# A change to a kernel

A Trainium2 kernel in raw Bass. Each change is traced through the code before it is run; then its result is given, and at the end why.

## The inputs

From the reference program:

~~~python
kernel_name = 'mk_flamingo_gated_d1_seqx_r4_4a05f3'
~~~

The reference program's inputs, by name, type and shape:

~~~text
x: float32 [16, 100, 256]
ctx_1024: float32 [16, 361, 256]
g_xattn: float32 [1]
g_ffn: float32 [1]
L0_xattn_Wq: float32 [256, 256]
L0_xattn_bq: float32 [256]
L0_xattn_Wk: float32 [256, 256]
L0_xattn_bk: float32 [256]
L0_xattn_Wv: float32 [256, 256]
L0_xattn_bv: float32 [256]
L0_xattn_Wh: float32 [256, 256]
L0_xattn_bh: float32 [256]
L0_ffn_norm_w: float32 [256]
L0_ffn_w1: float32 [1024, 256]
L0_ffn_w3: float32 [1024, 256]
L0_ffn_w2: float32 [256, 1024]
L0_ffn_gate_w: float32 [8, 256]
L0_ffn_a1: float32 [8, 16, 256]
L0_ffn_b1: float32 [8, 1024, 16]
L0_ffn_a3: float32 [8, 16, 256]
L0_ffn_b3: float32 [8, 1024, 16]
L0_ffn_a2: float32 [8, 16, 1024]
L0_ffn_b2: float32 [8, 256, 16]
~~~

## The kernel

This version passes the check below. Parts that the changes do not touch are left out, as marked.

~~~python
from contextlib import ExitStack
import concourse.bass as bass
from concourse import mybir
ALU = mybir.AluOpType
ACT = mybir.ActivationFunctionType
F32 = mybir.dt.float32
F32R = mybir.dt.float32r
U32 = mybir.dt.uint32
I32 = mybir.dt.int32
AX = mybir.AxisListType
B, S, D = 16, 100, 256
T, TP = 361, 362
H, DH = 16, 16
KT = D // 128
NQ = 4
T0 = [0, 121, 241]
TW = [121, 120, 120]
NT = len(T0)
# ... lines 19 to 24 stand in the diff
ER = E_ * R
LN_EPS, RMS_EPS = 1e-5, 1e-6
def spread(ap, axis, n):
    return ap.broadcast_to([n if i == axis else w for i, w in enumerate(ap.shape)])
def program(nc, x, ctxT, g_x, g_f, wqT, bq, wkT, bk, wvT, bv, whT, bh,
            norm_w, w1T, w3T, w2T, agT, b1T, b3T, a2T, b2T, out):
    es = ExitStack()
# ... lines 32 to 38 stand in the diff
        ident = sb("ident", [128, 128])
        stats = sb("stats", [S, B, 6])
        mv = sb("mv", [S, B, 2])
        rv = sb("rv", [S, B])
        rstd = sb("rstd", [S, B])
        nmr = sb("nmr", [S, B])
# ... lines 45 to 65 left out
        tx = sb("tx", [S, 4, D])
        with ExitStack() as early:
            sb0 = lambda n, s, d=F32: early.enter_context(nc.sbuf_tensor(n, s, d))
            wq = sb0("wq", [128, KT, D])
            xn = sb0("xn", [S, 8, D])
            xnT = sb0("xnT", [128, KT, B * S])
            qn = sb0("qn", [128, 2, 2, 4, KT, S], F32R)
        shapes = (("w1", [128, KT, F]), ("w3", [128, KT, F]), ("b1s", [ER, F]), ("b3s", [ER, F]), ("a2", [128, FT, ER]),
                  ("ag", [128, KT, E_ + 2 * ER]), ("w2", [128, FT, D]))
        with ExitStack() as whole:
            w1, w3, b1s, b3s, a2 = [whole.enter_context(nc.sbuf_tensor(n, sh, F32)) for n, sh in shapes[0:5]]
            whole.enter_context(nc.sbuf_tensor("ag_gap", shapes[5][1], F32))
# ... lines 78 to 81 left out
        b2s = sb("b2s", [ER, D])
        mid = ExitStack()
        sba = lambda n, s, d=F32: mid.enter_context(nc.sbuf_tensor(n, s, d))
        wst = sba("wst", [128, 2, KT, D])
        wkv = sba("wkv", [128, 2, 2, KT, D], F32R)
        craw = sba("craw", [128, 2, KT, TP])
        cth = sba("cth", [128, 2, 2, KT, TP], F32R)
        KS, QS = [None] * 3, [None] * 3
        KS[1] = sba("KS1", [97, 4, KT, TP], F32R)
        QS[1] = sba("QS1", [97, 4, 2, KT, S], F32R)
        kn = sba("kn", [128, 2, 2, KT, TP], F32R)
        for n in (2, 0):
            KS[n] = sba(f"KS{n}", [97, 4, KT, TP], F32R)
            QS[n] = sba(f"QS{n}", [97, 4, 2, KT, S], F32R)
        va = sba("va", [121, 3, NT, H, VW])
        pt = sba("pt", [121, UN, CS])
        wh = sba("wh", [128, KT, D])
        bqs = sba("bqs", [128, KT])
        bks = sba("bks", [128, KT])
        bhs = sba("bhs", [S, D])
# ... lines 102 to 111 stand in the diff
        w2h = sb("w2h", [128, FT, D], F32R)
        tth, ttl, uth, utl, mk, wbT = [[None] * 2 for _ in range(6)]
        tth[0] = sb("tth0", [128, KT, CS], F32R)
        ttl[0] = sb("ttl0", [128, KT, CS], F32R)
        uTh = sb("uTh", [ER, 2, CS], F32R)
        uTl = sb("uTl", [ER, 2, CS], F32R)
        wbT[0] = sb("wbT0", [128, 2, CS])
# ... lines 119 to 131 left out
        with ExitStack() as half:
            zt = half.enter_context(nc.sbuf_tensor("zt", [ER, 2, CS], F32))
# ... lines 134 to 139 left out
        ps = [es.enter_context(nc.psum_tensor(f"bank{i}", [128, 512], F32)) for i in range(8)]
        pS, pT, pO, pP = ps[0:2], ps[2:5], ps[5], ps[6:8]
# ... lines 142 to 148 left out
        row_bank = lambda b, half: ps[0] if (b, half) == (B - 1, 1) else pP[(1, 0)[half]]
# ... lines 150 to 152 left out
        lo_half, hi_half = slice(0, F // 2), slice(F // 2, F)
        lo_f, hi_f = slice(0, FT // 2), slice(FT // 2, FT)
        pieces = [(ag[:], agx[:, 0], agx[:, 1])]
        for cs, fs in ((lo_half, lo_f), (hi_half, hi_f)):
            pieces += [(w1[:, :, cs], w1h[:, :, cs], w1l[:, :, cs]), (w3[:, :, cs], w3h[:, :, cs], w3l[:, :, cs]),
                       (b1s[:, cs], b1h[:, cs], b1l[:, cs]), (b3s[:, cs], b3h[:, cs], b3l[:, cs]),
# ... lines 159 to 165 stand in the diff
        m = {n: sem("s_" + n) for n in names}
        QD = 6 * 16
        kst = [[sem(f"s_kst{i}_{g}") for g in range(4)] for i in range(3)]
        klst = [[sem(f"s_klst{i}_{g}") for g in range(4)] for i in range(3)]
        q_first = sem("s_q_first")
        x_half = sem("s_x_half")
# ... lines 172 to 181 left out
        def wait(eng, name, value):
            s = m[name] if isinstance(name, str) else name
            if isinstance(value, int) and value <= 0:
                return
            eng.wait_ge(s, value)
        STEPS = range(-2, B + 2)
        has_k = lambda i: 0 <= i + 2 < B
# ... lines 189 to 191 left out
        has_o = lambda i: 0 <= i - 1 < B
        has_y = lambda i: 0 <= i - 1 <= B
        @block.sync
        def _(sp):
            def x_load(c):
                sp.dma_start(xs[:, 4 * c:4 * c + 4, :], x[4 * c:4 * c + 4].rearrange("b s d -> s b d")).then_inc(x_in[c], 16)
            sp.dma_start(xs[:, 0:2, :], x[0:2].rearrange("b s d -> s b d")).then_inc(x_in[0], 16)
            sp.dma_start(wq[:], wqT).then_inc(m["wq_in"], 16)
            sp.dma_start(bqs[:], bq).then_inc(m["wq_in"], 16)
            x_load(1)
            sp.wait_ge(ctx_in[0], 16)
            x_load(2)
            x_load(3)
            sp.wait_ge(m["ones"], 1)
            for n in range(1, 3):
                sp.dma_start(KS[n][96:97].rearrange("o g j t -> o (g j t)").bitcast(F32),
                             KS[0][96:97].rearrange("o g j t -> o (g j t)").bitcast(F32)).then_inc(ones_in, 16)
            def k_stack(b, g):
                for row in (0, 32):
                    sp.dma_start(KS[b % 3][row:row + 32, g, :, :].rearrange("p j t -> p (j t)").bitcast(F32),
                                 kn[32 * g:32 * g + 32, b % 2, 0, :, :].rearrange("p j t -> p (j t)").bitcast(F32)).then_inc(kst[b % 3][g], 16)
            def body(i):
                if i == -2:
                    for hl in range(2):
                        sp.wait_ge(m[("q_h", "q_l")[hl]], KT)
                        sp.dma_start(q_dram[hl, :, 0, 0:KT * S], qn[:, 0, hl, 0].rearrange("p j s -> p (j s)").bitcast(F32)).then_inc(q_first, 16)
                    sp.wait_ge(m["act_kh"], KT)
                    k_stack(0, 0)
                    sp.wait_ge(m["zero"], 3)
                    sp.wait_ge(q_first, 32)
                    src = q_dram[0].rearrange("(g o p) c s -> o p g c s", g=4, o=2)
                    for row in (0, 64):
                        for odd in range(2):
                            sp.dma_start(QS[0][row + DH * odd:row + DH * odd + DH, :, odd, :, :].rearrange("p g j s -> p g (j s)").bitcast(F32),
                                         src[odd][:, :, 0, 0:KT * S]).then_inc(qs0, 16)
                    for g in range(1, 4):
                        k_stack(0, g)
                    sp.wait_ge(m["q_l"], 2 * KT)
                    for hl in range(2):
                        sp.dma_start(q_dram[hl, :, 0, KT * S:], qn[:, 0, hl, 1:].rearrange("p b j s -> p (b j s)").bitcast(F32)).then_inc(q_out[0], 16)
                if i == -1:
                    sp.wait_ge(m["q_l"], 3 * KT)
                    for hl in range(2):
                        sp.dma_start(q_dram[hl, :, 1, :], qn[:, 1, hl].rearrange("p b j s -> p (b j s)").bitcast(F32)).then_inc(q_out[1], 16)
                    sp.wait_ge(m["act_kh"], KT * 2)
# ... lines 237 to 240 left out
                    sp.dma_start(v_dram.rearrange("(h s) d -> h s d", h=H), spread(bv.rearrange("(h o d) -> h o d", h=H, o=1), 1, S)).then_inc(m["w_in"], 16)
                    sp.dma_start(wh[:], whT).then_inc(m["w_in"], 16)
                if has_k(i) and i >= 0:
                    wait(sp, "pe_st", i * UN)
                    sp.wait_ge(m["pe_s"], i * H + H)
                    sp.wait_ge(m["act_kh"], KT * (i + 3))
                    k_stack(i + 2, 0)
                if has_k(i) and i >= 0:
                    for g in range(1, 4):
# ... lines 250 to 263 stand in the diff
                body(i)
                if i == B - 2:
                    for dst, src in second_halves:
                        sp.dma_start(dst, src).then_inc(m["fw2_in"], 16)
            for b in range(0, B, 2):
                sp.wait_ge(m["f_out"], b // 2 + 1)
                sp.dma_start(out[b:b + 2].rearrange("b s d -> s b d"), xs[:, b:b + 2, :]).then_inc(m["done"], 16)
            sp.wait_ge(m["done"], 16 * (B // 2))
        @block.gpsimd
        def _(pool):
            nc.gpsimd.memset(ident[:], 0.0).then_inc(m["ident_ok"], 1)
            pool.wait_ge(m["ident_ok"], 1)
            nc.gpsimd.affine_select(out=ident[:], in_=ident[:], compare_op=ALU.not_equal, fill=1.0, base=0,
# ... lines 277 to 289 left out
            def q_load(b, row, hl):
                src = q_dram[hl].rearrange("(g o p) c s -> o p g c s", g=4, o=2)[:, :, :, b // 4, b % 4 * KT * S:(b % 4 + 1) * KT * S]
                for odd in range(2):
                    pool.dma_start(QS[b % 3][row + DH * odd:row + DH * odd + DH, :, odd, :, :].rearrange("p g j s -> p g (j s)").bitcast(F32),
                                   src[odd]).then_inc(qst[b % 3], 16)
# ... lines 295 to 297 left out
            def k_stack_low(b):
                pool.wait_ge(m["dve_kl"], KT * b + KT)
# ... lines 300 to 304 left out
            def late_load(n):
# ... lines 306 to 308 left out
                dst, src = late[n]
                pool.dma_start(dst, src).then_inc(m["fw_in"], 16)
# ... lines 311 to 315 left out
            src = q_dram[1].rearrange("(g o p) c s -> o p g c s", g=4, o=2)
            for odd in range(2):
                pool.dma_start(QS[0][32 + DH * odd:32 + DH * odd + DH, :, odd, :, :].rearrange("p g j s -> p g (j s)").bitcast(F32),
                               src[odd][:, :, 0, 0:KT * S]).then_inc(qst[0], 16)
# ... lines 320 to 322 left out
            def body(i):
# ... lines 324 to 327 left out
                if i >= -1 and has_k(i):
                    wait(pool, "pe_st", i * UN)
# ... lines 330 to 338 left out
                if i >= 0 and has_k(i):
                    wait(pool, "pe_st", i * UN)
                    wait(pool, "pe_s", i * H + H)
# ... lines 342 to 346 left out
                if i == -1:
                    pool.dma_start(bhs[:], spread(bh.rearrange("(o d) -> o d", o=1), 0, S)).then_inc(m["sm_in"], 16)
                    pool.dma_start(gx[:], spread(g_x.rearrange("(o d) -> o d", o=1), 0, 128)).then_inc(m["sm_in"], 16)
                    pool.dma_start(gf[:], spread(g_f.rearrange("(o d) -> o d", o=1), 0, 128)).then_inc(m["sm_in"], 16)
# ... lines 351 to 358 left out
            def second_u(n, low):
# ... lines 360 to 364 left out
                nc.gpsimd.tensor_tensor((uth, utl)[low][n % 2][:, 2:4], (uTh, uTl)[low][:].bitcast(F32),
                                        spread(md[:].rearrange("p (o s) -> p o s", o=1), 1, 2), ALU.mult).then_inc(m["p_u1"], 1)
# ... lines 367 to 400 left out
        def _(act):
# ... lines 402 to 407 left out
            def high_w(w):
                wait(act, ("wk_in", "wv_in")[w], (32, 16)[w])
                nc.scalar.activation(wkv[:, w, 0], wst[:, w], ACT.Copy).then_inc(m["wkv_h"], 1)
            def ctx_high():
                act.wait_ge(ctx_in[1], 16)
                act.wait_ge(m["craw_ok"], 1)
                nc.scalar.activation(cth[:, 1, 0], craw[:, 1], ACT.Copy).then_inc(m["ctx_ha"], 1)
            def ctx_high_of(b):
                act.wait_ge(ctx_sw[b % 2], 16 * (b // 2))
                act.wait_ge(m["pe_v"], NT * (b - 1))
                nc.scalar.activation(cth[:, b % 2, 0], craw[:, b % 2], ACT.Copy).then_inc(m["ctx_h"], 1)
            def turned(n):
                act.wait_ge(m["xnT_t"], n + 1)
                nc.scalar.activation(xnT[:, :, 2 * n * S:2 * (n + 1) * S].rearrange("p k (b s) -> p b k s", b=2),
                                     (pT[2], pO)[n % 2][:, 0:2 * KT * S].rearrange("p (b k s) -> p b k s", b=2, k=KT),
                                     ACT.Copy).then_inc(m["xnT_ok"], 1)
# ... lines 424 to 433 left out
            def k_high(b, j):
# ... lines 435 to 438 left out
                nc.scalar.activation(kn[:, b % 2, 0, j, :], pP[(1, 0)[j]][:, 0:TP], ACT.Identity,
                                     bias=bks[:, j:j + 1]).then_inc(m["act_kh"], 1)
            def v_out(b, t):
                bank = (pS[0], pS[1], pT[2])[t] if b == 0 else pP[1] if b == 1 and t == 1 else pP[0]
                act.wait_ge(m["pe_v"], NT * b + t + 1)
                nc.scalar.activation(va[0:TW[t], b % 3, t, :, 0:DH],
                                     bank[0:TW[t], 0:D].rearrange("p (h d) -> p h d", h=H),
                                     ACT.Copy).then_inc(m["act_v"], 1)
            def row_out(b, half):
                row_copy(b, half)
                row_send(b, half)
            def row_copy(b, half):
                act.wait_ge(m["pe_cT"], 2 * b + half + 1)
                wait(act, ("cr_a", "cr_b")[half], 16 * b)
                nc.scalar.activation(crow[:, half, :], row_bank(b, half)[0:H // 2, 0:S], ACT.Copy).then_inc(m["act_c"], 1)
            def row_send(b, half):
                act.wait_ge(m["act_c"], 2 * b + half + 1)
                act.dma_start(QS[b % 3][96:97, 2 * half:2 * half + 2, :, :, :].rearrange("o a b c d -> o (a b c d)").bitcast(F32),
                              crow[:, half, :].bitcast(F32)).then_inc(m[("cr_a", "cr_b")[half]], 16)
            def expo(b, u):
                n = b * UN + u
                t = u % NT
                act.wait_ge(m["pe_st"], n + 1)
                wait(act, "pe_pv", n - UN + 1)
                nc.scalar.activation(pt[0:TW[t], u, :], pT[u % 3][0:TW[t], 0:CS], ACT.Exp,
                                     scale=float(DH) ** -0.5).then_inc(m["act_e"], 1)
# ... lines 465 to 515 left out
            def w_high(p):
                whole_w, high, low = pieces[p]
                if p == 0:
                    act.wait_ge(m["fw_in"], 8 * 16)
                    act.wait_ge(m["pe_v"], NT * B)
                    act.wait_ge(m["pe_st"], (B - 2) * UN)
                if p == 7:
                    act.wait_ge(m["fw2_in"], 6 * 16)
                nc.scalar.activation(high, whole_w, ACT.Copy).then_inc(m["a_w"], 1)
# ... lines 525 to 529 left out
            def tokens_high(n, j):
                act.wait_ge(m["pe_t1"], 2 * n + j + 1)
                if n == 0:
                    act.wait_ge(m["pe_st"], (B - 2) * UN)
                bank = pX[n][j]
                nc.scalar.activation(tth[n % 2][:, j], bank[:, 0:CS], ACT.Copy, scale=nw[:, j:j + 1]).then_inc(m["a_tth"], 1)
# ... lines 536 to 539 left out
            def u_high(n, a):
                act.wait_ge(m["pe_u"], 2 * n + a + 1)
                nc.scalar.activation(uTh[:, a], bU[n][a][:, 0:CS], ACT.Copy).then_inc(m["a_uh"], 1)
# ... lines 543 to 547 left out
            def slot_high(g, slot):
                act.wait_ge(m["d_aw"], 2 * g + slot + 1)
                wait(act, "pe_z", g - 1)
                nc.scalar.activation(awh[:, g % 2, slot], hb[:, slot], ACT.Copy).then_inc(m["a_awh"], 1)
            def sum_high(g):
                act.wait_ge(m["d_aws"], g + 1)
                wait(act, "pe_fy", g - 1)
                nc.scalar.activation(awsh[:, g % 2], aws[:], ACT.Copy).then_inc(m["a_sh"], 1)
            def out_half(c):
                act.wait_ge(m["pe_b2"], 2 * c + 1)
# ... lines 558 to 567 stand in the diff
                    k_high(b, 0)
                expo(i, 1)
                if has_k(i):
                    k_high(b, 1)
                expo(i, 2)
                if i == B - 2:
# ... lines 574 to 577 left out
                if has_k(i):
                    wait(act, "pe_pv", i * UN)
# ... lines 580 to 585 left out
                if has_k(i):
# ... lines 587 to 596 left out
                if has_k(i):
# ... lines 598 to 607 left out
                if i == B - 3:
                    for k in range(4):
                        normed_x(0, k)
                if i == B - 2:
                    w_high(2)
                    w_high(3)
# ... lines 614 to 622 stand in the diff
                w_high(4)
                u_high(0, 0)
                expo(i, 3)
                expo(i, 4)
                u_high(0, 1)
                expo(i, 5)
# ... lines 629 to 635 left out
                expo(i, 10)
                expo(i, 11)
                w_high(6)
                normed_x(1, 2)
                normed_x(1, 3)
                nc.scalar.activation(warm_s[:], nmr[:, 0:1], ACT.Silu).then_inc(m["silu_ok"], 1)
# ... lines 642 to 650 stand in the diff
                silu(g, 0)
                if c == 0 and 1 <= f < 4:
                    w_high(5 + 2 * f)
                    w_high(6 + 2 * f)
                if more and f < 2 and c:
                    normed_x(c + 1, 2 * f)
# ... lines 657 to 670 left out
                    tokens_high(c + 1, 0)
                    tokens_high(c + 1, 1)
                if more and f == 4:
                    u_high(c + 1, 0)
                    u_high(c + 1, 1)
            out_half(NC - 1)
# ... lines 677 to 682 stand in the diff
            def ctx_high(b):
                if b == 0:
                    dve.wait_ge(ctx_in[0], 16)
                else:
                    dve.wait_ge(ctx_sw[b % 2], 16 * (b // 2))
                    dve.wait_ge(m["pe_v"], NT * (b - 1))
# ... lines 689 to 695 left out
            def spread_of(n, b0, b1):
# ... lines 697 to 702 left out
                nc.vector.reciprocal(rv[:, b0:b1], rv[:, b0:b1]).then_inc(m["st3"], 1)
# ... lines 704 to 716 left out
            def k_low(b, j):
# ... lines 718 to 721 left out
                nc.vector.scalar_tensor_tensor(kn[:, b % 2, 1, j, :], pP[(1, 0)[j]][:, 0:TP], bks[:, j:j + 1],
                                               kn[:, b % 2, 0, j, :].bitcast(F32), ALU.add, ALU.subtract).then_inc(m["dve_kl"], 1)
            def variance(b):
                dve.wait_ge(m["dve_x1"], b + 1)
# ... lines 726 to 728 left out
            def root(group, k):
# ... lines 730 to 736 left out
                elif k == 1:
                    last = nc.vector.tensor_scalar(gi[:, r], tmpv[:, r].bitcast(I32), 1, None, ALU.logical_shift_right)
                elif k == 2:
                    last = nc.vector.tensor_scalar(scl[:, r].bitcast(I32), gi[:, r], -1.0, float(0x5F3759DF), ALU.mult, ALU.add)
                elif k == 12:
                    last = nc.vector.scalar_tensor_tensor(nms[:, r], mv[:, r, 0], -1.0, scl[:, r], ALU.mult, ALU.mult)
                elif k % 3 == 0:
                    last = nc.vector.tensor_tensor(rt[:, r], tmpv[:, r], scl[:, r], ALU.mult)
                elif k % 3 == 1:
# ... lines 746 to 773 left out
            def weights_of_two(n):
                dve.wait_ge(m["pe_w"], n + 1)
                for slot, half in ((0, 0.5), (1, -0.5)):
                    nc.vector.tensor_scalar(wbT[n % 2][:, slot], bW[n][:, 0:CS], half, 0.5, ALU.mult, ALU.add).then_inc(m["d_wb"], 1)
# ... lines 778 to 785 left out
            def first_u(n, low):
                dve.wait_ge(m["d_mk"], 2 * n + 2)
                dve.wait_ge(m["d_ul"], 2 * n + 2)
                nc.vector.tensor_tensor((uth, utl)[low][n % 2][:, 0:2], (uTh, uTl)[low][:].bitcast(F32),
                                        spread(mk[n % 2][:, 0:1], 1, 2), ALU.mult).then_inc(m["d_u0"], 1)
# ... lines 791 to 822 left out
                wait(dve, "pe_b2", 2 * c)
                nc.vector.tensor_tensor(zm[:], zt[:, 0], zt[:, 1], ALU.add).then_inc(m["d_zm"], 1)
            def out_half(c):
                dve.wait_ge(m["pe_b2"], 2 * c + 2)
                nc.vector.tensor_copy(fo[:, 1], pY[1][:, 0:CS]).then_inc(m["d_fo"], 1)
            def added(c, pair):
# ... lines 829 to 847 stand in the diff
                nc.vector.scalar_tensor_tensor(xs[:, i - 2, :], pP[1][0:S, 0:D], tgx[0:S, :], xs[:, i - 2, :],
                                               ALU.mult, ALU.add).then_inc(m["dve_x1"], 1)
            def head(b, h):
                n = b * H + h
                dve.wait_ge(m["pe_s"], n + 1)
                if h % 8 == 0:
                    wait(dve, "pe_cT", 2 * b - 1 + h // 8)
                pos = h // 4 * 4 + h % 2 * 2 + h % 4 // 2
                nc.vector.tensor_reduce(nmax[:, h // 8, pos % 8:pos % 8 + 1], pS[h % 2][0:S, 0:T], AX.X, ALU.max, negate=True).then_inc(m["dve_s"], 1)
# ... lines 857 to 908 left out
            def body(i):
                b = i + 2
                head(i + 1, 0)
                head(i + 1, 1)
                head(i + 1, 2)
                head(i + 1, 3)
# ... lines 915 to 920 stand in the diff
                if has_o(i):
                    shares(i)
                head(i + 1, 6)
                head(i + 1, 7)
                if has_o(i):
                    quotient(i)
# ... lines 927 to 940 left out
                if i == 1:
                    dve.wait_ge(m["pe_y"], 1)
                    dve.wait_ge(m["tg_ok"], 1)
                    nc.vector.tensor_tensor(bhs[:], pP[1][0:S, 0:D], bhs[:], ALU.add).then_inc(m["bh_ok"], 1)
                    dve.wait_ge(m["bh_ok"], 1)
                    nc.vector.tensor_scalar(tbh[:], bhs[:], tgx[0:S, :], None, ALU.mult).then_inc(m["tbh_ok"], 1)
                elif has_y(i):
                    first_sum(i)
                if i >= 3:
                    variance(i - 3)
                if i in (11, 12):
                    for k in range(7 * (i - 11), 7 * (i - 11) + 6):
                        root(0, k)
# ... lines 954 to 963 stand in the diff
                masks(0)
                turned_o(i)
                first_u(0, 0)
                first_u(0, 1)
                first_sum(i)
                weights_of_two(0)
                variance(13)
            for i in range(0, B - 1):
                body(i)
            last_step(B - 1)
            dve.wait_ge(m["tgf_ok"], 1)
            for g in range(NC * FT):
                c, f = g // FT, g % FT
# ... lines 977 to 982 stand in the diff
                    first_sum(B)
                weighted(g, 0)
                if g == 1:
                    variance(14)
                if g == 2:
# ... lines 988 to 1030 left out
            nc.vector.tensor_tensor(zm[:], zt[:, 0], zt[:, 1], ALU.add).then_inc(m["d_zm"], 1)
            out_half(NC - 1)
            added(NC - 1, 0)
            added(NC - 1, 1)
        @block.tensor
        def _(pe):
# ... lines 1037 to 1042 stand in the diff
                    pe.wait_ge(m["xn_ok"], 2 * n + 2 if n == 0 else 2 * n)
                if n == 2:
                    pe.wait_ge(m["act_v"], 3)
                wait(pe, "xnT_ok", n - 1)
                for k in range(2):
                    for j in range(KT):
                        last = nc.tensor.transpose((pT[2], pO)[n % 2][:, (k * KT + j) * S:(k * KT + j + 1) * S],
                                                   xn[:, (2 * n + k) % 8, j * 128:(j + 1) * 128], ident[0:S, 0:S])
                last.then_inc(m["xnT_t"], 1)
            def q_proj(c, j):
# ... lines 1053 to 1057 left out
                for k in range(KT):
                    last = mm(pT[j][:, 0:CS], wq[:, k, j * 128:(j + 1) * 128], xnT[:, k, c * CS:(c + 1) * CS],
# ... lines 1060 to 1066 left out
            def k_part(b, j, p0, p1):
                for p in range(p0, p1):
                    (hw, hc), k = TERMS[p // KT], p % KT
                    last = mm(pP[(1, 0)[j]][:, 0:TP], wkv[:, 0, hw, k, j * 128:(j + 1) * 128],
# ... lines 1071 to 1075 left out
            def v_part(b, t, p0, p1):
                bank = (pS[0], pS[1], pT[2])[t] if b == 0 else pP[1] if b == 1 and t == 1 else pP[0]
                for p in range(p0, p1):
                    (hw, hc), k = TERMS[p // KT], p % KT
                    last = mm(bank[0:TW[t], 0:D], cth[:, b % 2, hc, k, T0[t]:T0[t] + TW[t]],
# ... lines 1081 to 1083 left out
            def s_head(b, h):
                n = b * H + h
# ... lines 1086 to 1095 left out
                wait(pe, "dve_s", n - 1)
                mm(pS[h % 2][0:S, 0:TP], QS[b % 3][0:96, g, h % 2, j, :], KS[b % 3][0:96, g, j, :],
                   start=True, stop=True).then_inc(m["pe_s"], 1)
            def row_turn(b, half):
                wait(pe, "dve_s", H * b + 8 * half + 8)
                rows = (72, H // 2)[half]
                nc.tensor.transpose(row_bank(b, half)[0:rows, 0:S], nmax[:, half, 0:rows],
                                    ident[0:S, 0:S]).then_inc(m["pe_cT"], 1)
            def second_rows(b):
                wait(pe, "act_v", min(NT * (b + 2), NT * B))
                wait(pe, "act_c", 2 * b)
                row_turn(b, 1)
            def st_unit(b, u):
                n = b * UN + u
# ... lines 1110 to 1112 left out
                if u == UN // 2:
                    wait(pe, "cr_b", 16 * (b + 1))
                wait(pe, "act_e", n - 2)
                for j in range(KT):
                    last = mm(pT[u % 3][0:TW[t], j * 2 * S:(j + 1) * 2 * S],
                              KS[b % 3][:, q, j, T0[t]:T0[t] + TW[t]],
                              QS[b % 3][:, q, :, j, :], start=True, stop=True)
                last.then_inc(m["pe_st"], 1)
            def pv_unit(b, u):
# ... lines 1122 to 1158 stand in the diff
                    last = mm(pP[1][0:S, 0:D], ot[:, k, :], wh[:, k, :], start=k == 0, stop=k == KT - 1)
                last.then_inc(m["pe_y"], 1)
            tt, ut, agw = (tth, ttl), (uth, utl), (agx[:, 0], agx[:, 1])
            def token_turn(n, j):
                bank = pX[n][j]
                if n == 0:
                    if j == 0:
                        pe.wait_ge(m["act_c"], 2 * (B - 1))
                    else:
                        pe.wait_ge(m["d_ttl"], 1)
                elif n == 1:
                    pe.wait_ge(m["dve_x1"], B)
# ... lines 1171 to 1173 left out
                for k in range(4):
                    last = nc.tensor.transpose(bank[:, k * S:(k + 1) * S], tx[:, k, j * 128:(j + 1) * 128], ident[0:S, 0:S])
                last.then_inc(m["pe_t1"], 1)
            def gate(n):
                if n == 0:
                    pe.wait_ge(m["p_w"], 1)
                    pe.wait_ge(m["dve_s"], H * B)
                pe.wait_ge(m["d_ttl"], 2 * n + 2)
                for k in range(4):
                    cs, both = slice(k * S, (k + 1) * S), slice(2 * k * E_, 2 * (k + 1) * E_)
                    one = slice(2 * k * E_, (2 * k + 1) * E_)
                    mm(bG[n][0:S, both], tth[n % 2][:, 0, cs], agx[:, :, 0, 0:E_], start=True, stop=False)
                    for j in range(KT):
                        mm(bG[n][0:S, one], ttl[n % 2][:, j, cs], agx[:, 0, j, 0:E_], start=False, stop=False)
                    last = mm(bG[n][0:S, both], tth[n % 2][:, 1, cs], agx[:, :, 1, 0:E_], start=False, stop=True)
                last.then_inc(m["pe_g"], 1)
            def u_proj(n):
                for a in range(2):
                    if a and n:
                        pe.wait_ge(m["d_lg"], n + 1)
                    elif a:
                        pe.wait_ge(m["act_c"], 2 * B)
                    for t, (hw, hc) in enumerate(TERMS):
                        for j in range(KT):
                            last = mm(bU[n][a][:, 0:CS], agw[hw][:, j, E_ + a * ER:E_ + (a + 1) * ER],
                                      tt[hc][n % 2][:, j, :], start=t + j == 0, stop=t + j == 3)
                    last.then_inc(m["pe_u"], 1)
            def index_turn(n):
                pe.wait_ge(m["d_ul"], 2 * n + 2)
                pe.wait_ge(m["d_ix"], n + 1)
                for slot in range(2):
                    for k in range(4):
                        last = nc.tensor.transpose(bI[n][slot][:, k * S:(k + 1) * S], spread(pk[:, slot, k:k + 1], 1, 128), ident[0:S, 0:S])
                last.then_inc(m["pe_ix"], 1)
            def weight_turn(n):
                pe.wait_ge(m["d_mk"], 2 * n + 2)
                pe.wait_ge(m["a_th"], n + 1)
                for k in range(4):
                    last = nc.tensor.transpose(bW[n][:, k * S:(k + 1) * S], spread(th[:, k:k + 1], 1, 128), ident[0:S, 0:S])
                last.then_inc(m["pe_w"], 1)
            def up(g, a):
                c, f = g // FT, g % FT
                fs = slice(f * 128, (f + 1) * 128)
                if g == 0:
                    pe.wait_ge(m["act_e"], B * UN)
# ... lines 1219 to 1225 left out
                for t, (hw, hc) in enumerate(TERMS):
                    for j in range(KT):
                        mm(pU[a][:, 0:CS], up_w[a][hw][:, j, fs], tt[hc][c % 2][:, j, :], start=t + j == 0, stop=False)
                if f == 0 and a == 0:
                    pe.wait_ge(m["d_u0"], 2 * c + 2)
                for t, (hw, hc) in enumerate(TERMS):
                    last = mm(pU[a][:, 0:CS], up_b[a][hw][:, fs], ut[hc][c % 2][:, a, :], start=False, stop=t == 2)
                last.then_inc(m[("pe_h1", "pe_h3")[a]], 1)
            def delta(g, a):
# ... lines 1235 to 1239 left out
                    pe.wait_ge(m["d_hb"], 2 * g + 1)
                if f == 0 and a == 0:
                    pe.wait_ge(m["p_u1"], 2 * c + 2)
                for t, (hw, hc) in enumerate(TERMS):
                    last = mm(pU[a][:, 0:CS], up_b[a][hw][:, fs], ut[hc][c % 2][:, 2 + a, :], start=False, stop=t == 2, skip_group_check=True)
                last.then_inc(m[("pe_h1", "pe_h3")[a]], 1)
# ... lines 1246 to 1252 stand in the diff
                if g == FT // 2:
                    pe.wait_ge(m["d_w"], 5)
                pe.wait_ge(m["a_awh"], 2 * g + 2)
                for slot in range(2):
                    for hw, w in enumerate((a2h, a2l)):
                        mm(pZ[slot][:, 0:CS], w[:, f, :], awh[:, g % 2, slot], start=f + hw == 0, stop=False)
                pe.wait_ge(m["p_awl"], 2 * g + 2)
                for slot in range(2):
                    last = mm(pZ[slot][:, 0:CS], a2h[:, f, :], awl[:, g % 2, slot], start=False, stop=f == FT - 1)
                last.then_inc(m["pe_z"], 1)
            def down(g, half):
                c, f = g // FT, g % FT
                ds = slice(half * 128, (half + 1) * 128)
                if f == 0 and c:
                    pe.wait_ge(m[("a_fo", "d_fo")[half]], c)
                if half == 0:
# ... lines 1269 to 1275 left out
                for t, (hw, hc) in enumerate(TERMS):
                    last = mm(pY[half][:, 0:CS], (w2h, w2l)[hw][:, f, ds], (awsh, awsl)[hc][:, g % 2], start=f + t == 0, stop=False)
                if half:
                    last.then_inc(m["pe_fy"], 1)
            def low_last(slot):
                f = FT - 1
                pe.wait_ge(m["a_awh"], 2 * LAST + slot + 1)
                for w in (a2h, a2l):
                    mm(pZ[slot][:, 0:CS], w[:, f, :], awh[:, LAST % 2, slot], start=False, stop=False)
# ... lines 1285 to 1288 left out
                mm(pZ[slot][:, 0:CS], a2h[:, f, :], awl[:, LAST % 2, slot], start=False, stop=True).then_inc(m["pe_z"], 1)
            def down_last(slot):
                for half in range(2):
                    ds = slice(half * 128, (half + 1) * 128)
                    for t, (hw, hc) in enumerate(TERMS):
                        mm(pY[half][:, 0:CS], (w2h, w2l)[hw][:, FT - 1, ds], (awh, awl)[hc][:, LAST % 2, slot], start=False, stop=False)
            def out_turn_last():
                pe.wait_ge(m["d_wb"], 2 * NC)
                pe.wait_ge(m["a_fo"], NC)
                for k in range(4):
                    nc.tensor.transpose(ps[6 + k // 2][0:S, k % 2 * D:k % 2 * D + 128], fo[:, 0, k * S:(k + 1) * S], ident[:])
                pe.wait_ge(m["d_fo"], NC)
                for k in range(4):
                    col = k % 2 * D + 128
                    last = nc.tensor.transpose(ps[6 + k // 2][0:S, col:col + 128], fo[:, 1, k * S:(k + 1) * S], ident[:])
                    if k % 2:
                        last.then_inc(m["pe_out"], 1)
            def down_low(c):
                pe.wait_ge(m["d_zm"], c + 1)
                for half in range(2):
                    mm(pY[half][:, 0:CS], b2s[:, half * 128:(half + 1) * 128], zm[:], start=False, stop=True).then_inc(m["pe_b2"], 1)
            def out_turn(c):
# ... lines 1311 to 1313 left out
                for k in range(4):
                    for half in range(2):
                        col = k % 2 * D + half * 128
                        last = nc.tensor.transpose(ps[6 + k // 2][0:S, col:col + 128], fo[:, half, k * S:(k + 1) * S], ident[:])
                    if k % 2:
                        last.then_inc(m["pe_out"], 1)
            for _ in range(34):
                nc.tensor.transpose(pP[0][:, 0:128], ident[:], ident[:])
# ... lines 1322 to 1337 left out
            pe.wait_ge(m["dve_kl"], 1)
# ... lines 1339 to 1341 left out
            pe.wait_ge(m["dve_kl"], 2)
# ... lines 1343 to 1351 left out
            pe.wait_ge(m["dve_kl"], 3)
# ... lines 1353 to 1355 left out
            pe.wait_ge(m["dve_kl"], 4)
# ... lines 1357 to 1359 left out
            pe.wait_ge(m["act_c"], 1)
# ... lines 1361 to 1374 left out
            def body(i):
# ... lines 1376 to 1381 left out
                if has_k(i):
                    if i == 2:
                        pe.wait_ge(m["tbh_ok"], 1)
                    pe.wait_ge(m["act_c"], 2 * i + 1)
                    wait(pe, "dve_x1", i - 2)
# ... lines 1387 to 1389 left out
                if has_k(i):
# ... lines 1391 to 1393 left out
                if has_k(i):
                    pe.wait_ge(m["act_c"], 2 * i + 2)
                    k_part(b, 1, 0, 3)
                s_head(i + 1, 4)
                st_unit(i, 1)
                if has_k(i):
# ... lines 1400 to 1407 stand in the diff
                if i == B - 2:
                    token_turn(0, 0)
                s_head(i + 1, 7)
                st_unit(i, 5)
                if has_k(i):
                    pe.wait_ge(m["dve_kl"], KT * b + 2)
                    v_part(b, 0, 0, 3)
                    v_part(b, 0, 3, 6)
                st_unit(i, 6)
                s_head(i + 1, 8)
# ... lines 1418 to 1427 stand in the diff
                    v_part(b, 1, 0, 3)
                s_head(i + 1, 10)
                if has_k(i):
                    v_part(b, 1, 3, 6)
                if has_y(i):
                    on_turn(i)
# ... lines 1434 to 1439 left out
                if has_k(i):
# ... lines 1441 to 1448 left out
                s_head(i + 1, 15)
                for u in range(UN):
                    pv_unit(i, u)
                second_rows(i + 1)
            def last_step(i):
                st_unit(i, 0)
# ... lines 1455 to 1461 stand in the diff
                st_unit(i, 5)
                st_unit(i, 6)
                st_unit(i, 7)
                index_turn(0)
                on_turn(i)
                st_unit(i, 8)
# ... lines 1468 to 1472 left out
                for u in range(UN):
                    pv_unit(i, u)
            for i in range(0, B - 1):
                body(i)
            last_step(B - 1)
            for g in range(NC * FT):
                c, f = g // FT, g % FT
# ... lines 1480 to 1487 stand in the diff
                    down_low(c - 1)
                if g:
                    low(g - 1)
                delta(g, 0)
                if g == 2:
# ... lines 1493 to 1521 left out
def kernel(**inputs):
    import numpy as np
    import concourse.bacc as bacc
    from concourse.bass_utils import run_bass_kernel_spmd
    a = {k: np.asarray(v) for k, v in inputs.items()}
    halves = lambda w: np.ascontiguousarray(w.T.reshape(w.shape[1] // 128, 128, w.shape[0]).transpose(1, 0, 2))
# ... lines 1528 to 1534 stand in the diff
        "ctxT": np.ascontiguousarray(a["ctx_1024"].transpose(0, 2, 1).reshape(B, KT, 128, T).transpose(0, 2, 1, 3)),
        "g_x": a["g_xattn"], "g_f": a["g_ffn"],
        "wqT": halves(p("Wq")[order]), "bq": cols(p("bq")[order]), "wkT": halves(p("Wk")[order]), "bk": cols(p("bk")[order]),
        "wvT": halves(p("Wv")), "bv": p("bv"), "whT": halves(p("Wh")), "bh": p("bh"),
        "norm_w": cols(f("norm_w")), "w1T": halves(f("w1")), "w3T": halves(f("w3")), "w2T": halves(f("w2")),
        "agT": halves(gate_a),
        "b1T": np.ascontiguousarray(f("b1").transpose(0, 2, 1).reshape(ER, F)),
        "b3T": np.ascontiguousarray(f("b3").transpose(0, 2, 1).reshape(ER, F)),
        "a2T": halves(f("a2").reshape(ER, F)),
        "b2T": np.ascontiguousarray(f("b2").transpose(0, 2, 1).reshape(ER, D)),
# ... lines 1545 to 1547 left out
    for n in INPUTS:
        arrays[n] = laid[n]
        args.append(nc.dram_tensor(n, laid[n].shape, mybir.dt.from_np(laid[n].dtype), kind="ExternalInput").ap())
    args.append(nc.dram_tensor("y", (B, S, D), F32, kind="ExternalOutput").ap())
# ... lines 1552 to 1554 left out
~~~

## The check

Each version is built for the chip and then run in the instruction-level simulator with its race detector on. The run must end, and the outputs must be finite and agree with the reference within bounds. A version can fail by a data race, a semaphore race, a deadlock, NaN or inf, wrong values, a read of memory that it has not written, or a refusal by the build. The simulator fills memory that was never written with NaN and refuses most reads of bytes that still belong to an earlier tile.

## Change 1, to the kernel above

~~~diff
--- before.py
+++ after.py
@@ -19,6 +19,8 @@
 UN = NQ * NT
 VW = DH + 1
 CS = 4 * S
+OC = 13
+RG = 2 * OC
 NC = B // 4
 E_, R, F = 8, 16, 1024
 FT = F // 128
@@ -32,7 +34,7 @@
     with es:
         sb = lambda n, s, d=F32: es.enter_context(nc.sbuf_tensor(n, s, d))
         sem = lambda n: es.enter_context(nc.semaphore(n))
-        o_dram = nc.dram_tensor("o_dram", [B, H * S, DH], F32, kind="Internal").ap()
+        o_dram = nc.dram_tensor("o_dram", [B, OC, 128, DH], F32, kind="Internal").ap()
         v_dram = nc.dram_tensor("v_dram", [H * S, DH], F32, kind="Internal").ap()
         q_dram = nc.dram_tensor("q_dram", [2, 128, NC, 4 * KT * S], F32, kind="Internal").ap()
         xs = sb("xs", [S, B, D])
@@ -102,10 +104,10 @@
         tbh = sba("tbh", [S, D])
         nmax = sba("nmax", [S, 2, 72])
         crow = sba("crow", [H // 2, 2, S], F32R)
-        osb = sba("osb", [128, NQ, S])
-        rz = sba("rz", [S, H])
-        on = sba("on", [S, H, DH])
-        xr = sba("xr", [S, D])
+        oT = sba("oT", [128, OC, 32])
+        rz = sba("rz", [128, OC])
+        on = sba("on", [128, OC, DH])
+        xr = sba("xr", [4 * RG, D])
         ot = sba("ot", [128, KT, S])
         mid.close()
         w1h, w3h, b1h, b3h, a2h = [sb(n + "h", sh, F32R) for n, sh in shapes[0:5]]
@@ -159,7 +161,7 @@
                        (a2[:, fs], a2h[:, fs], a2l[:, fs]), (w2[:, fs], w2h[:, fs], w2l[:, fs])]
         names = ("wq_in wk_in wv_in w_in sm_in cr_a cr_b exp_ok xo xi zero craw_ok ident_ok st0 st1 st2 st3 rstd_ok nmr_ok xb_ok xn_ok xn1_ok xnT_t xnT_ok ones va_ok "
                  "q_mm q_h q_l tg_ok bh_ok tbh_ok wkv_h wkv_l ctx_ha ctx_h ctx_l pe_k act_kh dve_kl pe_v act_v "
-                 "pe_cT act_c pe_s dve_s pe_st act_e pe_pv act_o pe_oT dve_rz dve_on pe_onT dve_ot pe_y dve_x1 done "
+                 "pe_cT act_c pe_s dve_s pe_st act_e pe_pv pO_ok xr_ok xv dve_o dve_rz dve_on pe_onT dve_ot pe_y dve_x1 done "
                  "fw_in fw2_in iota_ok erow_s erow_ok tgf_ok g0 g1 nw a_w p_w a_tx pe_t1 a_tth d_ttl pe_g d_lg d_max d_idx d_dm d_ix d_w silu_ok a_th "
                  "nm_ok pe_u a_uh d_ul pe_ix d_mk p_md pe_w d_wb d_u0 p_u1 pe_h1 pe_h3 a_sil d_hb d_aw a_awh p_awl d_aws a_sh p_sl d_al "
                  "pe_z d_zt d_zm pe_fy pe_b2 a_fo d_fo pe_out f_out").split()
@@ -250,14 +252,21 @@
                         k_stack(i + 2, g)
                 if has_o(i):
                     wait(sp, "dve_on", i)
-                    sp.dma_start(o_dram[i - 1].rearrange("(h s) d -> s h d", h=H), on[:]).then_inc(m["xo"], 16)
+                    sp.dma_start(o_dram[i - 1].rearrange("c p d -> p c d"), on[:]).then_inc(m["xo"], 16)
                 if i == 0:
                     sp.wait_ge(m["w_in"], 2 * 16)
-                    sp.dma_start(xr[:], v_dram.rearrange("(r c) d -> r (c d)", c=H)).then_inc(m["xi"], 16)
+                    sp.wait_ge(m["xr_ok"], 1)
+                    src = v_dram.rearrange("(r c) d -> r (c d)", c=H)
+                    for half in range(2):
+                        for g in range(4):
+                            row = half * 4 * OC + OC * g
+                            sp.dma_start(xr[row:row + OC - half], src[25 * g + half:25 * g + 25:2]).then_inc(m["xv"], 16)
                 if has_o(i):
                     wait(sp, "xo", 16 * i)
                     wait(sp, "pe_onT", i)
-                    sp.dma_start(xr[:], o_dram[i - 1].rearrange("(r c) d -> r (c d)", c=H)).then_inc(m["xi"], 16)
+                    for half in range(2):
+                        sp.dma_start(xr[half * 4 * OC:(half + 1) * 4 * OC],
+                                     o_dram[i - 1].rearrange("c (g h p) d -> h g c (p d)", g=4, h=2)[half]).then_inc(m["xi"], 16)
             second_halves = ((w1[:, :, hi_half], w1T[:, :, hi_half]), (w3[:, :, hi_half], w3T[:, :, hi_half]), (b1s[:, hi_half], b1T[:, hi_half]),
                              (b3s[:, hi_half], b3T[:, hi_half]), (a2[:, hi_f], a2T[:, hi_f]), (w2[:, hi_f], w2T[:, hi_f]))
             for i in STEPS:
@@ -558,10 +567,6 @@
                 nc.scalar.activation(fo[:, 0], pY[0][:, 0:CS], ACT.Copy).then_inc(m["a_fo"], 1)
             def body(i):
                 b = i + 2
-                if has_o(i):
-                    wait(act, "pe_pv", i * UN)
-                    wait(act, "pe_oT", i - 1)
-                    nc.scalar.activation(osb[:].rearrange("p q s -> p (q s)"), pO[:, 0:CS], ACT.Copy).then_inc(m["act_o"], 1)
                 row_out(i, 1)
                 expo(i, 0)
                 if has_k(i):
@@ -614,9 +619,6 @@
             def last_step(i):
                 row_out(i, 1)
                 expo(i, 0)
-                act.wait_ge(m["pe_pv"], i * UN)
-                act.wait_ge(m["pe_oT"], i - 1)
-                nc.scalar.activation(osb[:].rearrange("p q s -> p (q s)"), pO[:, 0:CS], ACT.Copy).then_inc(m["act_o"], 1)
                 expo(i, 1)
                 expo(i, 2)
                 halves_of_weight(0)
@@ -642,9 +644,6 @@
             for i in range(0, B - 1):
                 body(i)
             last_step(B - 1)
-            act.wait_ge(m["pe_pv"], B * UN)
-            act.wait_ge(m["pe_oT"], B - 1)
-            nc.scalar.activation(osb[:].rearrange("p q s -> p (q s)"), pO[:, 0:CS], ACT.Copy).then_inc(m["act_o"], 1)
             for g in range(NC * FT):
                 c, f = g // FT, g % FT
                 more = c + 1 < NC
@@ -677,6 +676,8 @@
         @block.vector
         def _(dve):
             nc.vector.memset(nmax[:], 0.0).then_inc(m["nm_ok"], 1)
+            nc.vector.memset(pO[:, 0:OC * 32], 1.0).then_inc(m["pO_ok"], 1)
+            nc.vector.memset(xr[:], 0.0).then_inc(m["xr_ok"], 1)
             nc.vector.memset(va[:, :, :, :, DH:VW], 1.0).then_inc(m["va_ok"], 1)
             nc.vector.memset(craw[:, :, :, T:TP], 0.0).then_inc(m["craw_ok"], 1)
             nc.vector.memset(KS[0][96:97].bitcast(F32), 1.0).then_inc(m["ones"], 1)
@@ -829,19 +830,23 @@
                 dve.wait_ge(m["pe_out"], 2 * c + pair + 1)
                 xb = xs[:, 4 * c + 2 * pair:4 * c + 2 * pair + 2, :].rearrange("p b d -> p (b d)")
                 nc.vector.scalar_tensor_tensor(xb, ps[6 + pair][0:S, 0:2 * D], tgf[0:S, :], xb, ALU.mult, ALU.add).then_inc(m["f_out"], 1)
+            def blocks_turned(i):
+                dve.wait_ge(m["pe_pv"], i * UN)
+                wait(dve, "dve_on", i - 1)
+                nc.vector.transpose(oT[:].rearrange("p c d -> p (c d)"), pO[:, 0:OC * 32]).then_inc(m["dve_o"], 1)
             def shares(i):
-                dve.wait_ge(m["pe_oT"], i)
-                o3 = pP[1][0:S, :].rearrange("p (h c) -> p h c", c=32)
-                nc.vector.reciprocal(rz[:].rearrange("p (h o) -> p h o", o=1), o3[:, :, DH:VW]).then_inc(m["dve_rz"], 1)
+                dve.wait_ge(m["dve_o"], i)
+                nc.vector.reciprocal(rz[:].rearrange("p (c o) -> p c o", o=1), oT[:, :, DH:VW]).then_inc(m["dve_rz"], 1)
             def quotient(i):
-                o3 = pP[1][0:S, :].rearrange("p (h c) -> p h c", c=32)
                 dve.wait_ge(m["dve_rz"], i)
                 wait(dve, "xo", 16 * (i - 1))
-                nc.vector.tensor_tensor(on[:], o3[:, :, 0:DH], spread(rz[:].rearrange("p (h o) -> p h o", o=1), 2, DH),
+                nc.vector.tensor_tensor(on[:], oT[:, :, 0:DH], spread(rz[:].rearrange("p (c o) -> p c o", o=1), 2, DH),
                                         ALU.mult).then_inc(m["dve_on"], 1)
             def turned_o(i):
                 dve.wait_ge(m["pe_onT"], i)
-                nc.vector.tensor_copy(ot[:].rearrange("p k s -> p (k s)"), pP[1][:, 0:KT * S]).then_inc(m["dve_ot"], 1)
+                for half in range(2):
+                    nc.vector.tensor_copy(ot[:].rearrange("p k (g s) -> p k g s", g=4)[:, :, :, half:25:2],
+                                          pP[1][:, 0:KT * 4 * RG].rearrange("p (k h g c) -> p h k g c", k=KT, h=2, g=4)[:, half, :, :, 0:OC - half]).then_inc(m["dve_ot"], 1)
             def first_sum(i):
                 dve.wait_ge(m["pe_y"], i)
                 wait(dve, "xb_ok", i - 1)
@@ -915,6 +920,8 @@
                 if has_k(i):
                     k_low(b, 0)
                 head(i + 1, 4)
+                if has_o(i):
+                    blocks_turned(i)
                 head(i + 1, 5)
                 if has_k(i):
                     k_low(b, 1)
@@ -954,10 +961,11 @@
                 if i == 11:
                     root(0, 6)
             def last_step(i):
+                blocks_turned(i)
+                shares(i)
+                quotient(i)
                 logits(0)
                 best_two(0)
-                shares(i)
-                quotient(i)
                 u_low(0, 0)
                 u_low(0, 1)
                 variance(12)
@@ -977,6 +985,7 @@
                 more = c + 1 < NC
                 gated(g, 0)
                 if g == 0:
+                    blocks_turned(B)
                     shares(B)
                     quotient(B)
                 if g == 1:
@@ -1037,6 +1046,8 @@
             mm = nc.tensor.matmul
             pe.wait_ge(m["ident_ok"], 2)
             def turn(n):
+                if n == 1:
+                    pe.wait_ge(m["pO_ok"], 1)
                 if n == 1:
                     pe.wait_ge(m["xn1_ok"], 2)
                 else:
@@ -1122,37 +1133,27 @@
                 n = b * UN + u
                 q, t = u // NT, u % NT
                 if u == 0:
-                    wait(pe, "act_o", b)
+                    wait(pe, "dve_o", b)
                     pe.wait_ge(m["act_v"], NT * (b + 1))
                 pe.wait_ge(m["act_e"], n + 1)
                 for g in range(4):
-                    last = mm(pO[32 * g:32 * g + VW, q * S:(q + 1) * S], va[0:TW[t], b % 3, t, 4 * q + g, :],
+                    last = mm(pO[32 * g:32 * g + VW, q * S:(q + 1) * S], va[0:TW[t], b % 3, t, 4 * g + q, :],
                               pt[0:TW[t], u, g * S:(g + 1) * S], start=t == 0, stop=t == NT - 1)
                 last.then_inc(m["pe_pv"], 1)
-            def o_turn(i):
-                if has_k(i):
-                    wait(pe, "dve_kl", KT * (i + 2) + 1)
-                else:
-                    wait(pe, "act_c", min(2 * i + 1, 2 * B))
-                    wait(pe, "dve_x1", i - 2)
-                wait(pe, "act_o", i)
-                for q in range(NQ):
-                    last = nc.tensor.transpose(pP[1][0:S, q * 128:(q + 1) * 128], osb[:, q, :], ident[:])
-                last.then_inc(m["pe_oT"], 1)
             def on_turn(i):
                 if has_s(i):
                     wait(pe, "act_c", 2 * i + 3)
-                elif has_o(i):
-                    wait(pe, "dve_on", i)
                 else:
                     wait(pe, "dve_x1", i - 2)
-                wait(pe, "xi", 16 * i)
+                if i == 1:
+                    pe.wait_ge(m["xv"], 128)
+                wait(pe, "xi", 32 * (i - 1))
                 for j in range(KT):
-                    last = nc.tensor.transpose(pP[1][:, j * S:(j + 1) * S],
-                                               xr[:, j * 128:(j + 1) * 128], ident[0:S, 0:S])
+                    last = nc.tensor.transpose(pP[1][:, j * 4 * RG:(j + 1) * 4 * RG],
+                                               xr[:, j * 128:(j + 1) * 128], ident[0:4 * RG, 0:4 * RG])
                 last.then_inc(m["pe_onT"], 1)
             def y_proj(i):
-                wait(pe, "dve_ot", i)
+                wait(pe, "dve_ot", 2 * i)
                 if i == 1:
                     pe.wait_ge(m["w_in"], 2 * 16)
                 for k in range(KT):
@@ -1246,7 +1247,7 @@
             def low(g):
                 c, f = g // FT, g % FT
                 if g == 0:
-                    pe.wait_ge(m["act_o"], B)
+                    pe.wait_ge(m["dve_o"], B)
                     pe.wait_ge(m["p_w"], 6)
                 elif f == 0:
                     pe.wait_ge(m["d_zt"], 2 * c)
@@ -1400,8 +1401,6 @@
                     k_part(b, 1, 3, 6)
                 s_head(i + 1, 5)
                 st_unit(i, 2)
-                if has_o(i):
-                    o_turn(i)
                 st_unit(i, 3)
                 st_unit(i, 4)
                 s_head(i + 1, 6)
@@ -1418,10 +1417,10 @@
                 st_unit(i, 7)
                 s_head(i + 1, 9)
                 st_unit(i, 8)
-                if has_o(i):
-                    pe.wait_ge(m["dve_on"], i)
+                if has_k(i):
+                    pe.wait_ge(m["dve_kl"], KT * b + 1)
                 else:
-                    pe.wait_ge(m["dve_kl"], KT * b + 1)
+                    pe.wait_ge(m["dve_x1"], i - 2)
                 row_turn(i + 1, 0)
                 if has_k(i):
                     pe.wait_ge(m["act_v"], NT * b + 1)
@@ -1455,7 +1454,6 @@
                 st_unit(i, 1)
                 st_unit(i, 2)
                 gate(0)
-                o_turn(i)
                 u_proj(0)
                 st_unit(i, 3)
                 st_unit(i, 4)
@@ -1480,8 +1478,6 @@
                 n = c + 1
                 up(g, 0)
                 up(g, 1)
-                if g == 0:
-                    o_turn(B)
                 if g == 1:
                     y_proj(B)
                 if c and f == 1:
@@ -1528,7 +1524,7 @@
     cols = lambda v: np.ascontiguousarray(v.reshape(-1, 128).T)
     p = lambda n: a["L0_xattn_" + n]
     f = lambda n: a["L0_ffn_" + n]
-    order = np.arange(D).reshape(4, KT, 2 * DH).transpose(1, 0, 2).reshape(-1)
+    order = np.arange(D).reshape(KT, 2, 4, DH).transpose(0, 2, 1, 3).reshape(-1)
     gate_a = np.concatenate([f("gate_w"), f("a1").reshape(ER, D), f("a3").reshape(ER, D)], axis=0)
     laid = {
         "x": a["x"],
~~~

### Trace

1. Hunks in order.
 - Constants: OC=13, RG=26.
 - DRAM `o_dram` becomes [16,13,128,16].
 - SBUF tail of `mid`: `osb` is replaced by `oT` [128,13,32]; `rz` [128,13], `on` [128,13,16], `xr` [104,256].
 - Semaphores: `act_o`, `pe_oT` go; `pO_ok`, `xr_ok`, `xv`, `dve_o` come.
 - Sync: new store layout, eight `v_dram` loads, two loads per step on `xi`.
 - ACT: three `osb` copies go.
 - DVE: memsets of `pO` and `xr`; `blocks_turned`; `shares` and `quotient` read `oT`; `turned_o` is two copies; new call places.
 - PE: `turn(1)` waits `pO_ok`; `pv_unit` takes head 4g+q; `o_turn` goes; `on_turn`, `y_proj`, `low` and the `row_turn` wait change.
 - Host: `order`.

2. Head numbering. `st_unit` puts slot (q,j,odd) at column block g=2j+odd. The old `order` gave position (j,q,odd,p) the head 4q+2j+odd. The new one, `reshape(KT, 2, 4, DH).transpose(0, 2, 1, 3)`, gives 8j+4·odd+q = 4g+q. `va[..., 4 * g + q, :]` matches. Wq, bq, Wk and bk all use `order`, and row maxima stay tied to physical slots. Consistent.

3. Block transpose. `pO` row 32g+d, column n=q·100+s, with n=32c+r, lands at `oT[32g+r, c, d]`. The Trainium skill says the VectorE transpose is 32×32 blocks, each on its own, which is this map. 13·32=416 columns, 1664 bytes, fit the 2 KiB bank. VectorE may read PSUM fp32, and it has a single PSUM input.

4. Are all 128×416 elements written? The memset covers them. Odd `turn` calls overwrite columns 0:400 on 128 partitions with finite data, and `pv_unit` overwrites rows 32g..32g+16. Columns 400:416 keep 1.0, so block 12 with r≥16 has denominator 1.0 and quotient 1. `start=True` clears bits, not data. The memset comes before PE through `pO_ok` at n=1, and `blocks_turned(1)` waits `pe_pv` 12, which follows it on PE. No NaN.

5. Row order. Flat row of head-major output is (400g+n)/16 = 25g+2c+h, h=0 or 1. The load view `c (g h p) d -> h g c (p d)` gives [4,13,256] per half into 52 rows: row 52h+13g+c. (p d) merges, strides 16 and 1. Destination is [52,256], source three-dimensional; `row_send` already pairs [1,800] with [8,100], so the two shapes need not match. `on_turn` makes columns j·104+52h+13g+c. `turned_o` reads `(k h g c)`: 2·2·4·13=208, taking 13 or 12, into `ot` column 25g+2c+h. Right; the odd c=12 rows are dropped.

6. Bias pass. Half 0: source 25g, step 2, 13 rows. Half 1: 25g+1 to 25g+23, 12 rows; destination lengths 13 and 12. The four remaining rows hold 0 from the memset, ordered by `xr_ok`. Eight loads give `xv` 128, the full total, and `on_turn(1)` waits 128. `w_in` 32 orders the DRAM write of `v_dram` first. Closed.

7. `xi`. Sync step 1 adds 32 and `on_turn(2)` waits 32; step 8 reaches 256, `on_turn(9)` waits 256; step 16 reaches 512, `on_turn(17)` waits 512. Sync waits `pe_onT` i before each reload, so no later pair can fill an earlier wait, and `xr` is not overwritten while read. `dve_ot` is 2 per step, and `y_proj` waits 2i.

8. DVE hazards, where program order is no fence for read after write. `shares` waits `dve_o` i; `quotient` waits `dve_rz` i; `blocks_turned` waits `dve_on` i-1 before rewriting `oT`, which also frees `rz`. `on` is rewritten after `xo` 16(i-1). The store waits `dve_on` i and the reload waits `xo` 16i. Ordered.

9. Bank pO. `pv_unit(b,0)` waits `dve_o` b, so PE does not write while VectorE reads; the reader needs `pe_pv` 12i. b=0: no wait, and no reader. b=15: `dve_o` 15 from the head of `last_step`. `low(0)` waits `dve_o` 16, produced at g=0 after `gated(0, 0)`; PE reaches `low(0)` only in g=1, after up(0). No cycle.

10. Bank pP[1], where `o_turn` carried waits. `row_turn(i+1,0)` now follows `dve_kl` KT·b+1, after `k_low(b,0)`, which itself reads the ACT-written high part. At i=14 it waits `dve_x1` 12: `first_sum(13)` makes exactly 12. `on_turn(i)` waits `act_c` 2i+3, the copy of that row turn. `on_turn(15)` waits 13, from `first_sum(14)`; 16 waits 14; 17 waits 15. Every prior reader is covered.

11. Could `u_proj(0)` have leaned on `o_turn(15)`? Its first bank is named in omitted lines. It was not pP[1], since `shares(15)` read that bank after it. `gate(0)` already waits `d_ttl` 2 and `dve_s` 256. No printed dependency is lost.

12. ACT removals. `expo` carries its own `pe_pv` wait, and a `has_k` block still waits `pe_pv`. In the last steps `w_high` and `tokens_high` have their own waits. Nothing shown leaned on the copy.

13. Space and aliasing. The tail was 1600+64+1024+1024+800=4512 bytes; now 1664+52+832+1024+800=4372. It shrinks, but `xr` and `ot` start about 140 bytes lower, and later tensors reuse `mid` after `mid.close()`. The layout lines that decide which tensor lies there are omitted; nothing printed shows a clash. The early `xr` memset lies far past the 35840 bytes of early tensors.

14. Deadlock at start: the memsets wait on nothing. In body(i) `blocks_turned` needs only the previous body's `pv_unit`. It moves.

15. Weighing: the riskiest new access is the full-block read of `pO`, closed by the `pO_ok` wait in `turn(1)` plus `dve.wait_ge(m["pe_pv"], i * UN)`, with the write-back guarded by `wait(pe, "dve_o", b)`. The shifted tail addresses remain a small doubt. The forecast is that the version passes.

Verdict before the run: it passes the check (chance of passing: 82 in 100).

### Result

The version passed the check. It also gave the right result on a Trainium2 chip.

## Why change 1 passed

A near version was refused by the build:

~~~text
AssertionError: matmul: the stationary operand (lhsT) lowers to [[208, 128], [26, 4], [1, 25]], which must be a [K, M] pattern with exactly one free dimension (got 3 dims including the partition dim); slice or rearrange lhsT so its free dims merge (the compiler back end: "RHS AP can only have one free dimension")
  line 1043, in program: @block.tensor
  line 1473, in _: body(i)
  line 1445, in body: y_proj(i)
  line 1159, in y_proj: last = mm(pP[1][0:S, 0:D], ot[:, k].rearrange("p (g s) -> p g s", g=4)[:, :, 0:25], wh[:, k, :], start=k == 0, stop=k == KT - 1)
~~~

From that version to this one:

~~~diff
--- before.py
+++ after.py
@@ -109,5 +109,5 @@
         on = sba("on", [128, OC, DH])
         xr = sba("xr", [4 * RG, D])
-        ot = sba("ot", [128, KT, 4 * RG])
+        ot = sba("ot", [128, KT, S])
         mid.close()
         w1h, w3h, b1h, b3h, a2h = [sb(n + "h", sh, F32R) for n, sh in shapes[0:5]]
@@ -845,6 +845,7 @@
             def turned_o(i):
                 dve.wait_ge(m["pe_onT"], i)
-                nc.vector.tensor_copy(ot[:].rearrange("p k (c h) -> p k h c", h=2),
-                                      pP[1][:, 0:KT * 4 * RG].rearrange("p (k h c) -> p k h c", k=KT, h=2)).then_inc(m["dve_ot"], 1)
+                for half in range(2):
+                    nc.vector.tensor_copy(ot[:].rearrange("p k (g s) -> p k g s", g=4)[:, :, :, half:25:2],
+                                          pP[1][:, 0:KT * 4 * RG].rearrange("p (k h g c) -> p h k g c", k=KT, h=2, g=4)[:, half, :, :, 0:OC - half]).then_inc(m["dve_ot"], 1)
             def first_sum(i):
                 dve.wait_ge(m["pe_y"], i)
@@ -1153,9 +1154,9 @@
                 last.then_inc(m["pe_onT"], 1)
             def y_proj(i):
-                wait(pe, "dve_ot", i)
+                wait(pe, "dve_ot", 2 * i)
                 if i == 1:
                     pe.wait_ge(m["w_in"], 2 * 16)
                 for k in range(KT):
-                    last = mm(pP[1][0:S, 0:D], ot[:, k].rearrange("p (g s) -> p g s", g=4)[:, :, 0:25], wh[:, k, :], start=k == 0, stop=k == KT - 1)
+                    last = mm(pP[1][0:S, 0:D], ot[:, k, :], wh[:, k, :], start=k == 0, stop=k == KT - 1)
                 last.then_inc(m["pe_y"], 1)
             tt, ut, agw = (tth, ttl), (uth, utl), (agx[:, 0], agx[:, 1])
~~~

The place that could most easily break is the hand-over from the padded transpose to the matmul. `on_turn` leaves 104 columns per k in `pP[1]`, ordered (h g c) with c up to 13. The projection needs 100 rows in the order 25g+2c+h.

The near version kept the padding in `ot` and sliced it in `y_proj`. The message gives that operand as `[[208, 128], [26, 4], [1, 25]]`. Its step 26 does not merge with a run of 25, so two free dims remain, and the build demands exactly one. This rule comes from the message.

Here `turned_o` drops the padding while it copies. `half:25:2` takes 13 destinations for half 0 and 12 for half 1, matched by `0:OC - half`. That gives 4·(13+12)=100 dense columns per k. `ot` is [128, KT, S], so `ot[:, k, :]` has a single free dim of step 1, 100 long.

Two copies now raise `dve_ot`, and `wait(pe, "dve_ot", 2 * i)` asks for both. The old count i would have let the matmul start before all the copies were done (not run). In the padded columns, (h=1, c=12) stands for n=400 and above, outside the data, and is never copied.

The trace in hindsight. The forecast was right. Step 5 decided it: column 25g+2c+h, 13 or 12 taken, odd c=12 rows dropped; step 7 adds the 2-per-step count. Neither tests the shape of the stationary operand, the point on which the near version fell.

Step 14 is false in "needs only the previous body's `pv_unit`": `blocks_turned` also has `wait(dve, "dve_on", i - 1)`, met by the previous body's `quotient` on the same engine, so no cycle follows.

Step 11 reasons about a bank that only left-out lines name, and step 13 leaves the aliasing after `mid.close()` open. The pass settles both for the simulator, and the right result on the chip agrees. Recounted: 4512 and 4372 bytes, 140 less in sum; `xi` 512; `first_sum(13)` gives 12.

To carry over. When a change pads or reorders columns that later feed a matmul as lhsT, write out the operand's step and count pairs and see that the free dims merge into one; if the copy before it is split, recount the wait on its semaphore.
